# A change to a kernel

A Trainium2 kernel in raw Bass. Each change is traced through the code before it is run; then its result is given, and at the end why.

## The inputs

From the reference program:

~~~python
kernel_name = 'mk_gnn_ffn_d1_gnn_r32_0107b0'
~~~

The reference program's inputs, by name, type and shape:

~~~text
x: float32 [625, 256]
src: int32 [20000]
dst: int32 [20000]
L0_gnn_W0: float32 [512, 256]
L0_gnn_b0: float32 [256]
L0_gnn_W1: float32 [512, 256]
L0_gnn_b1: float32 [256]
L0_gnn_W2: float32 [512, 256]
L0_gnn_b2: float32 [256]
L0_gnn_Wf: float32 [1024, 256]
L0_gnn_bf: float32 [256]
L0_ffn_Wg: float32 [256, 8]
L0_ffn_bg: float32 [8]
L0_ffn_W1: float32 [8, 256, 512]
L0_ffn_b1: float32 [8, 512]
L0_ffn_W2: float32 [8, 512, 256]
L0_ffn_b2: float32 [8, 256]
~~~

## The kernel

This version passes the check below. Parts that the changes do not touch are left out, as marked.

~~~python
import concourse.bass as bass
from concourse import mybir
from contextlib import ExitStack
import numpy as np
NODES = 625
EDGES = 20000
D = 256
LEVELS = 3
EXPERTS = 8
HID = 512
EPS = 1e-5
P = 128
NT = -(-NODES // P)
NPAD = NT * P
LAST = NODES - (NT - 1) * P
KC = D // P
HC = HID // P
EP = 125
ET = EDGES // EP
EH = 2
EQ = ET // EH
assert EP * ET == EDGES and EQ * EH == ET and EQ <= P
CT = 4
UNITS = ET // CT
UNROLL = 8
RING = 4
TURNS = UNITS // UNROLL
PANES = 4
TURN_W = (9, 10, 13, 17, 19)
CHUNKS = UNROLL + 2 * (UNITS - UNROLL)
KSLOT = NT * max(TURN_W) * CT
SPLIT = 3 * P
SPLIT_CHUNK = UNROLL + 2 * (UNITS - 2 * UNROLL)
def chunks_of(u):
    if u < UNROLL:
        return [(u, 0, CT)]
    k = UNROLL + 2 * (u - UNROLL)
    return [(k, 0, CT // 2), (k + 1, CT // 2, CT // 2)]
def chunks_before(u):
    return chunks_of(u)[0][0] if u < UNITS else CHUNKS
def turn_of_chunk(k):
    return 0 if k < UNROLL else 1 + (k - UNROLL) // (2 * UNROLL)
WD = 36
GRING = 2
AW = NPAD + WD
MAX_PASSES = -(-NODES // WD)
LOW = 32
KEY = 1024
assert 2 * CT * EP < 4096
assert GRING * NT * WD * CT <= RING * KSLOT
WARM_GATE, WARM_ROUTE, WARM_GATHER = 6, 22, 14
ROUND = float(2 ** 30)
NOT_PICKED = 4096.0
MAX_TILES = (2 * NODES + EXPERTS * (P - 1)) // P
MAX_PAIRS = MAX_TILES // 2
SLOT_TILES = 2 * (MAX_PAIRS + 2)
SPARE = NODES
FIXED = -(-2 * NODES // P)
AHEAD = 5
assert FIXED % 4 == 2 and SPARE + P <= NPAD + P
def build(nc, x, src, dst, W, B, Wf, bf, Wg, bg, W1, b1, W2, b2, out):
    f32, f32r = mybir.dt.float32, mybir.dt.float32r
    bf16, i32, i16, u32 = mybir.dt.bfloat16, mybir.dt.int32, mybir.dt.int16, mybir.dt.uint32
    ALU = mybir.AluOpType
    ACT = mybir.ActivationFunctionType
    AX = mybir.AxisListType
    ds = bass.ds
    ctx = ExitStack()
    with ctx:
        def sb(name, shape, dt, scope=ctx):
            return scope.enter_context(nc.sbuf_tensor(name, shape, dt))
        def sem(name):
            return ctx.enter_context(nc.semaphore(name))
# ... lines 74 to 91 left out
        x2_rows = nc.dram_tensor("x2_rows", (NPAD + P, D), f32, kind="Internal").ap()
# ... lines 93 to 143 left out
        ffn = ExitStack()
# ... lines 145 to 163 left out
        slot_1 = sb("slot_1", [P, 2, NT], f32, ffn)
        slot_i = sb("slot_i", [P, 2, NT], i32, ffn)
        tile_pos_i = sb("tile_pos_i", [P, 2, 2, NT], i32, ffn)
        tile_pos = sb("tile_pos", [P, 2, 2, NT], bf16, ffn)
        place_0 = sb("place_0", [P, NT], f32, ffn)
        place_1 = sb("place_1", [P, NT], f32, ffn)
        from_1 = sb("from_1", [P, 2, NT], f32, ffn)
        in_1 = sb("in_1", [P, 2, NT], f32, ffn)
        in_tile = sb("in_tile", [P, 2, SLOT_TILES, NT], bf16, ffn)
        tile_start = sb("tile_start", [1, SLOT_TILES], f32, ffn)
        tile_no = sb("tile_no", [P, SLOT_TILES], bf16, ffn)
        row_part = sb("row_part", [P, 2, NT], bf16, ffn)
        iota_pos = sb("iota_pos", [P, P, 2 * NT], bf16, ffn)
        hot_place = sb("hot_place", [P, P, 2 * NT], bf16, ffn)
        row_in_tile = sb("row_in_tile", [P, 2, 2, SLOT_TILES, NT], bf16, ffn)
        spare_row = sb("spare_row", [P, 1], f32, ffn)
        unused = sb("unused", [P, SLOT_TILES], f32, ffn)
        row_high = sb("row_high", [P, SLOT_TILES], f32, ffn)
        row_1 = sb("row_1", [P, SLOT_TILES], f32, ffn)
        row_of = sb("row_of", [P, SLOT_TILES], i32, ffn)
        past = sb("past", [1, SLOT_TILES, EXPERTS], f32, ffn)
        owner = sb("owner", [1, SLOT_TILES + 1], f32, ffn)
        owner_i = sb("owner_i", [1, SLOT_TILES + 1], i32, ffn)
        pairs_i = sb("pairs_i", [1, 2], i32, ffn)
        iota_p = sb("iota_p", [P, P], f32, ffn)
        hot_slot = sb("hot_slot", [P, 2, NT, P], f32, ffn)
        x2_f = sb("x2_f", [P, NT, D], f32, ffn)
        xg = sb("xg", [P, FIXED + 2, D], f32, ffn)
        row_put = sb("row_put", [P, 2], i32, ffn)
        row_get = sb("row_get", [P, 2], i32, ffn)
        xt = sb("xt", [P, KC, 2 * P], f32, ffn)
        h_pre = sb("h_pre", [P, 2, HID], f32, ffn)
        h_act = sb("h_act", [P, 2, HID], f32, ffn)
        h_t = sb("h_t", [P, HC, P], f32, ffn)
        warm = sb("warm", [P, NT], f32, ffn)
        y_sb = sb("y_sb", [P, 4, D], f32, ffn)
        ffn.close()
        bank = [ctx.enter_context(nc.psum_tensor(f"bank{i}", [P, 512], f32)) for i in range(2)]
        cnt_ps = ctx.enter_context(nc.psum_tensor("cnt_ps", [P, 1024], f32))
        bank += [cnt_ps[:, 0:512], cnt_ps[:, 512:1024]]
        bank += [ctx.enter_context(nc.psum_tensor("bank4", [P, 512], f32))]
        g_ps = [ctx.enter_context(nc.psum_tensor(f"g_ps{i}", [P, 512], f32)) for i in range(3)]
        def g_tile(t):
            return g_ps[t // 2][:, (t % 2) * D:(t % 2) * D + D]
# ... lines 208 to 284 left out
        xc_t_ready = sem("xc_t_ready")
        score_ps = sem("score_ps")
        both_ready = sem("both_ready")
        prefix_ps = sem("prefix_ps")
        hot_ready = sem("hot_ready")
        gathered = sem("gathered")
        x2_f_done = sem("x2_f_done")
        x2_stored = sem("x2_stored")
        get_taken = sem("get_taken")
        put_taken = sem("put_taken")
        x_got = [sem(f"x_got{b}") for b in range(FIXED + 2)]
        x_t_done = sem("x_t_done")
        scattered = sem("scattered")
        xt_ready = sem("xt_ready")
        up_done = sem("up_done")
        pre_ready = sem("pre_ready")
        act_ready = sem("act_ready")
        t_done = sem("t_done")
        h_t_ready = sem("h_t_ready")
        down_done = sem("down_done")
        y_ready = sem("y_ready")
        experts_ready = sem("experts_ready")
        row_pairs_ready = sem("row_pairs_ready")
        row_ps = sem("row_ps")
        rows_ready = sem("rows_ready")
        pool_turn = sem("pool_turn")
        x1_stored = sem("x1_stored")
        all_scattered = sem("all_scattered")
        block = ctx.enter_context(nc.Block())
        x_rows = x[0:(NT - 1) * P, :].rearrange("(t p) d -> p t d", p=P)
        HALVES = [(0, 3 * P), (3 * P, NPAD)]
        Z_OUT = [(h, c) for h in range(2) for c in range(KC)]
        def part(i):
            (h, c) = Z_OUT[i]
            return slice(*HALVES[h]), c
        def xn_bank(i):
            (a, b) = HALVES[Z_OUT[i][0]]
            return (bank[2], bank[3], bank[4], g_ps[0])[i][:, 0:b - a]
        def z_bank(i):
            return bank[i][:, 0:HALVES[Z_OUT[i][0]][1] - HALVES[Z_OUT[i][0]][0]]
        def own0_bank(i):
            (a, b) = HALVES[Z_OUT[i][0]]
            return (g_ps[0], bank[4])[i % 2][:, 0:b - a]
        def ys_bank(l, t):
            return bank[(4, 2, 3, 2, 3)[t] if l == 0 else (4, 2, 3)[t % 3]][:, 0:D]
        COLS = [slice(0, SPLIT), slice(SPLIT, NPAD)]
        def gather_ps(h):
            return (bank[0], g_ps[1])[h][:, 0:D].rearrange("p (k s) -> p k s", k=KC)
        def pairs(eng):
            return eng.value_load(pairs_i[0:1, 0:1], min_val=1, max_val=MAX_PAIRS - FIXED // 2)
        def odd_tile(eng):
            return eng.value_load(pairs_i[0:1, 1:2], min_val=0, max_val=1)
        def experts_of(kind, a, b):
            _, ids = nc.values_load_multi_w_load_instructions(
                owner_i[0:1, a:b], engines=(kind,), min_val=0, max_val=EXPERTS - 1,
                skip_runtime_bounds_check_because="a count of at most EXPERTS, cut to EXPERTS - 1 just above")
            return ids
        def xc_bank(t):
            return (bank[0], bank[1], g_ps[0], g_ps[1], bank[0])[t][:, 0:D]
        def up_bank(s):
            return (bank[1], g_ps[0])[s % 2]
        def expert_of(eng, s):
            return eng.value_load(owner_i[0:1, ds(s, 1)], min_val=0, max_val=EXPERTS - 1)
        def pane(k):
            return (bank[0], bank[1], g_ps[1], g_ps[2])[k % PANES][:, 0:NT * TURN_W[turn_of_chunk(k)]]
        def hot_keys(u, n=1):
            w, r = TURN_W[u // UNROLL], u % RING
            slots = hot_key[:].rearrange("p (r f) -> p r f", r=RING)
            return slots[:, r:r + n, 0:NT * w * CT].rearrange("p r (w i) -> p r w i", i=CT)
        def turn_keys(g):
            o = NT * sum(TURN_W[:g]) * CT
            return key_tables[:, o:o + NT * TURN_W[g] * CT].rearrange("p (n w i) -> p n w i", n=NT, i=CT)
        iota_key = key_tables[:, 0:NT * WD * CT].rearrange("p (f i) -> p f i", i=CT)
        gen_span = diag[:, 0:2, 0:UNITS]
        gen_width, gen_base_i = over[:, 0:UNITS], base_i[:, 0:UNITS]
        needed, widest, passes = flags[:, 0:MAX_PASSES], flags[:, CHUNKS:CHUNKS + 1], meta[:]
        def gen_keys():
            return hot_key[:, 0:GRING * NT * WD * CT].rearrange("p (r w i) -> p r w i", r=GRING, i=CT)
        def gen_pane(c):
            return bank[c % 2][:, 0:NT * WD].rearrange("p (n w) -> p n w", n=NT)
        def pass_count(eng):
            return eng.value_load(passes_i[0:1, 0:1], min_val=1, max_val=MAX_PASSES)
        def general(eng):
            return eng.value_load(meta_i[0:1, 0:1], min_val=0, max_val=1)
        def gen_start(eng, c):
            return eng.value_load(gen_base_i[0:1, ds(c, 1)], min_val=0, max_val=NPAD)
        def edge_cols(a):
            return bank[3 + a][0:EP, 0:ET].rearrange("p (j q) -> p q j", j=EH)
        def span_cols(a):
            return (bank[2], g_ps[0])[a][:, 0:EQ]
        @block.sync
        def _(sp):
            def load_weights(l):
                if l < LEVELS:
                    sp.dma_start(w_stage[:, 0:2, :, :],
                                 W[l].rearrange("(h k p) d -> p h k d", h=2, k=KC)).then_inc(w_in[l], 16)
                sp.dma_start(w_stage[:, 2, :, :],
                             Wf[l * D:(l + 1) * D, :].rearrange("(k p) d -> p k d", k=KC)).then_inc(w_in[l], 16)
            sp.dma_start(dst_nat[:], dst.rearrange("(q j e) -> q j e", j=EH, e=EP)).then_inc(dst_in, 16)
            sp.dma_start(src_nat[:], src.rearrange("(q j e) -> q j e", j=EH, e=EP)).then_inc(src_in, 16)
            sp.wait_ge(x_zeroed, 1)
            sp.dma_start(x_sb[:, 0:NT - 1, :], x_rows).then_inc(x_in, 16)
            sp.dma_start(x_sb[0:LAST, NT - 1, :], x[(NT - 1) * P:NODES, :]).then_inc(x_in, 16)
            load_weights(0)
            sp.wait_ge(b_zeroed, 1)
            for i, b in enumerate(B + [bf]):
                for row in (i, LOW + i):
                    sp.dma_start(b_rows[row:row + 1, :], b.unsqueeze(0)).then_inc(small_in, 16)
            sp.dma_start(b0_col[:], B[0].rearrange("(k p) -> p k", k=KC), allow_slow_non_contiguous=True)\
                .then_inc(b0_in, 16)
            sp.dma_start(wg_sb[:], Wg.rearrange("(k p) e -> p k e", k=KC)).then_inc(ffn_w_in, 16)
            sp.dma_start(bg_bc[:], bg.partition_broadcast(P)).then_inc(ffn_w_in, 16)
            for e in range(EXPERTS):
                sp.dma_start(w1_sb[:, e, :, :], W1[e].rearrange("(k p) h -> p k h", k=KC)).then_inc(ffn_w_in, 16)
                sp.dma_start(w2_sb[:, e, :, :], W2[e].rearrange("(k p) d -> p k d", k=HC)).then_inc(ffn_w_in, 16)
            for l in range(1, LEVELS + 1):
                sp.wait_ge(w_split, l)
                load_weights(l)
                if l == 2:
                    sp.wait_ge(g_added, 1)
                    sp.wait_ge(ut_ready, 4)
                    sp.wait_ge(consts, 9)
                    for e in range(EXPERTS):
                        sp.dma_start(b1_bc[:, e, :], b1[e].partition_broadcast(P)).then_inc(b1_in, 16)
                    sp.dma_start(b2_bc[:], b2.rearrange("e d -> (e d)").partition_broadcast(P)
                                 .rearrange("p (e d) -> p e d", e=EXPERTS)).then_inc(b2_in, 16)
            sp.wait_ge(x1_ready, NT)
            sp.dma_start(out[0:(NT - 1) * P, :].rearrange("(t p) d -> p t d", p=P), x1_sb[:, 0:NT - 1, :])\
                .then_inc(x1_stored, 16)
            sp.dma_start(out[(NT - 1) * P:NODES, :], x1_sb[0:LAST, NT - 1, :]).then_inc(x1_stored, 16)
            sp.dma_start(out[SPARE:, :], x1_sb[:, 0, :]).then_inc(x1_stored, 16)
            sp.wait_ge(x2_f_done, NT)
            sp.dma_start(x2_rows[0:NPAD, :].rearrange("(t p) d -> p t d", p=P), x2_f[:]).then_inc(x2_stored, 16)
            sp.dma_start(x2_rows[NPAD:, :], x2_f[:, 0, :]).then_inc(x2_stored, 16)
            sp.wait_ge(experts_ready, 2)
            more = pairs(sp)
            is_odd = odd_tile(sp)
            for h in range(2):
                sp.wait_ge(x_got[h], more * 16 + 16)
            sp.wait_ge(scattered, more * 32 + is_odd * 16 + FIXED * 16)
            sp.sem_inc(all_scattered, 1)
        @block.gpsimd
        def _(pool):
            n = [0]
            def chain(ins):
                n[0] += 1
                ins.then_inc(pool_chain, 1)
                pool.wait_ge(pool_chain, n[0])
            pool.memset(x_sb[:, NT - 1, :], 0.0).then_inc(x_zeroed, 1)
            chain(pool.memset(ident[:], 0.0))
            pool.affine_select(out=ident[:], in_=ident[:], compare_op=ALU.not_equal, fill=1.0, base=0,
                               pattern=[[-1, P]], channel_multiplier=1).then_inc(consts, 1)
            pool.iota(count_lo[:], pattern=[[1, P]], base=0, channel_multiplier=0,
                      allow_small_or_imprecise_dtypes=True).then_inc(consts, 1)
            pool.iota(count_key[:], pattern=[[KEY, NT], [1, max(TURN_W)]], base=0, channel_multiplier=0,
                      allow_small_or_imprecise_dtypes=True).then_inc(consts, 1)
            pool.memset(ones_sq[:].bitcast(f32), 1.0).then_inc(consts, 1)
# ... lines 442 to 447 left out
            pool.memset(ones_bf[:], 1.0).then_inc(consts, 1)
            pool.iota(steps[:], pattern=[[WD, MAX_PASSES]], base=0, channel_multiplier=0,
                      allow_small_or_imprecise_dtypes=True).then_inc(consts, 1)
            pool.memset(a_f[:], 0.0).then_inc(a_zeroed, 1)
            chain(pool.memset(tri_bf[:], 0.0))
            pool.affine_select(out=tri_bf[:], in_=tri_bf[:], compare_op=ALU.is_ge, fill=1.0, base=0,
                               pattern=[[-1, P]], channel_multiplier=1).then_inc(consts, 1)
            pool.wait_ge(consts, 1)
            chain(pool.tensor_tensor(row_mask[:], ident[:, 0:LEVELS + 1], ident[:, LOW:LOW + LEVELS + 1], ALU.add))
# ... lines 457 to 463 left out
            chain(pool.tensor_tensor(shift[:], mv[:, :, 0], rstd[:], ALU.mult))
            pool.tensor_scalar(shift[:], shift[:], -1.0, None, ALU.mult).then_inc(rstd_ready, 1)
            pool.wait_ge(small_in, 16 * 2 * (LEVELS + 1))
            chain(pool.tensor_copy(b_split[:], b_rows[:]))
# ... lines 468 to 470 left out
            for l in range(1, LEVELS):
                pool.tensor_tensor(b_level[:, l - 1, :], b_split[:].bitcast(f32),
                                   row_mask[:, l:l + 1].broadcast_to((P, D)), ALU.mult).then_inc(b_ready, 1)
            def split_weights(l):
                r = l % 2
# ... lines 476 to 492 left out
                pool.wait_ge(pool_chain, n[0])
                pool.sem_inc(w_split, 1)
            pool.wait_ge(span_read, 2)
            pool.wait_ge(max_read, 2)
# ... lines 497 to 501 left out
            pool.tensor_scalar(flags[:, 2 * CHUNKS - 2:], lo[:, SPLIT_CHUNK:SPLIT_CHUNK + 2], -1.0,
                               float(SPLIT - 1), ALU.mult, ALU.add).then_inc(flagged, 1)
            pool.wait_ge(a_added, 2 * NT)
            pool.iota(iota_key.rearrange("p (n w) i -> p n w i", n=NT),
                      pattern=[[KEY, NT], [1, WD], [0, CT]], base=0, channel_multiplier=0,
                      allow_small_or_imprecise_dtypes=True).then_inc(consts, 1)
            split_weights(1)
            for l in range(2, LEVELS + 1):
                split_weights(l)
            pool.wait_ge(x1_ready, NT)
            small = dict(allow_small_or_imprecise_dtypes=True)
            pool.iota(iota_e[:], pattern=[[0, NT], [1, EXPERTS]], base=0, channel_multiplier=0, **small)\
                .then_inc(ffn_consts, 1)
            pool.memset(round_off[:], -ROUND).then_inc(ffn_consts, 1)
            pool.memset(slot_end[:], 0.0).then_inc(ffn_consts, 1)
            pool.wait_ge(ffn_consts, 3)
            pool.affine_select(out=iota_e[:], in_=iota_e[:], compare_op=ALU.is_ge, fill=-1.0, base=NODES - 1,
                               pattern=[[-P, NT], [0, EXPERTS]], channel_multiplier=-1).then_inc(ffn_consts, 1)
            pool.iota(iota_p[:], pattern=[[1, P]], base=1, channel_multiplier=0, **small).then_inc(ffn_consts, 1)
            pool.iota(tile_start[:], pattern=[[P, SLOT_TILES]], base=0, channel_multiplier=0, **small)\
                .then_inc(ffn_consts, 1)
            pool.iota(tile_no[:], pattern=[[1, SLOT_TILES]], base=1, channel_multiplier=0, **small).then_inc(ffn_consts, 1)
            pool.iota(row_part[:, 0, :], pattern=[[1, NT]], base=0, channel_multiplier=0, **small).then_inc(ffn_consts, 1)
            pool.iota(row_part[:, 1, :], pattern=[[0, NT]], base=1, channel_multiplier=1, **small).then_inc(ffn_consts, 1)
            pool.iota(spare_row[:], pattern=[[0, 1]], base=SPARE + 1, channel_multiplier=1, **small).then_inc(ffn_consts, 1)
            pool.iota(iota_pos[:], pattern=[[1, P], [0, 2 * NT]], base=0, channel_multiplier=0, **small)\
                .then_inc(ffn_consts, 1)
            pool.wait_ge(rows_ready, 1)
            pool.wait_ge(x2_stored, 32)
            def gather(b, rows):
                pool.indirect_dma_start(
                    out=xg[:, b, :], out_offset=None, in_=x2_rows,
                    in_offset=bass.IndirectOffsetOnAxis(ap=rows, axis=0)).then_inc(x_got[b], 16)
            def scatter(b, rows):
                pool.indirect_dma_start(
                    out=out, out_offset=bass.IndirectOffsetOnAxis(ap=rows, axis=0),
                    in_=y_sb[:, b, :], in_offset=None, compute_op=ALU.add).then_inc(scattered, 16)
            for s in range(2, AHEAD):
                gather(s, row_of[:, s:s + 1])
            pool.wait_ge(x1_stored, 48)
            for s in range(FIXED):
                if s:
                    pool.wait_ge(scattered, s * 16)
                pool.wait_ge(y_ready, s + 1)
                scatter(s % 4, row_of[:, s:s + 1])
                if AHEAD + s < FIXED + 4:
                    gather((AHEAD + s) % (FIXED + 2), row_of[:, AHEAD + s:AHEAD + s + 1])
            more = pairs(pool)
            is_odd = odd_tile(pool)
            def next_put(s, h):
                pool.tensor_copy(row_put[:, h:h + 1], row_of[:, ds(s, 1)]).then_inc(put_taken, 1)
            def late_scatter(s, h, n_late):
                pool.wait_ge(put_taken, n_late)
                pool.wait_ge(y_ready, s + 1)
                pool.wait_ge(scattered, s * 16)
                pool.sem_inc(pool_turn, 1)
                scatter(2 + h, row_put[:, h:h + 1])
            pool.tensor_copy(row_put[:, 0:1], row_of[:, FIXED:FIXED + 1]).then_inc(put_taken, 1)
            with pool.Fori(0, more) as p:
                for h in range(2):
                    s = p * 2 + (FIXED + h)
                    late_scatter(s, h, p * 2 + (h + 1))
                    next_put(s + 1, 1 - h)
                    pool.wait_ge(x_t_done, s + 1)
                    pool.tensor_copy(row_get[:, h:h + 1], row_of[:, ds(s + 4, 1)]).then_inc(get_taken, 1)
                    pool.wait_ge(get_taken, p * 2 + (h + 1))
                    pool.sem_inc(pool_turn, 1)
                    gather(h, row_get[:, h:h + 1])
            with pool.If(is_odd > 0):
                late_scatter(more * 2 + FIXED, 0, more * 2 + 1)
        @block.scalar
        def _(act):
            act.wait_ge(consts, 1)
            act.activation(std[:], ident[:, 0:NT], ACT.Sqrt)
            act.activation(a_hi[:, 2:, :], ident[:, 0:1].unsqueeze(2).broadcast_to((P, NT - 2, AW)), ACT.Copy,
                           scale=0.0).then_inc(a_zeroed, 1)
            def key_table(g):
                w = TURN_W[g]
                act.copy(turn_keys(g), count_key[:, :, 0:w].unsqueeze(3).broadcast_to((P, NT, w, CT)))\
                    .then_inc(tables, 1)
            act.wait_ge(consts, 2)
            act.copy(iota_lo[:], count_lo[:].unsqueeze(2).broadcast_to((P, P, CT))).then_inc(tables, 1)
# ... lines 584 to 592 left out
            def chunk_starts(a):
                _, starts = nc.values_load_multi_w_load_instructions(
                    base_i[0:1, a:a + 8], engines=(mybir.EngineType.Activation,), min_val=0, max_val=NODES - 1,
                    skip_runtime_bounds_check_because="the least of a chunk's node numbers, which are below NODES")
                return starts
            def write_pair(g, a, starts):
                for k in (a, a + 1):
                    act.wait_ge(pane_done, k + 1)
                    if k >= 2:
                        act.wait_ge(a_written, k - 1)
                    act.copy((a_hi, a_f)[k % 2][:, :, ds(starts[k - a], TURN_W[g])],
                             pane(k).rearrange("p (n w) -> p n w", n=NT)).then_inc(a_written, 1)
            def write_chunks(g, a, b):
                for a in range(a, b, 8):
                    starts = chunk_starts(a)
                    for k in range(a, a + 8, 2):
                        write_pair(g, k, starts[k - a:k - a + 2])
# ... lines 610 to 615 left out
            def xn_row(t):
                act.activation(xn[:, t, :], x_sb[:, t, :], ACT.Identity, bias=shift[:, t:t + 1], scale=rstd[:, t:t + 1])\
                    .then_inc(xn_ready, 1)
            def w_upper(i):
                act.copy(w_hi[:, 0, :, i * D:(i + 1) * D], w_stage[:, (1, 0, 2)[i], :, :]).then_inc(w_hi_done, 1)
            def ht_upper(i):
                (h, c) = Z_OUT[i]
                act.wait_ge(xn_t_done, i + 1)
                a, b = HALVES[h]
                act.copy(ht_hi[:, c, a:b], xn_bank(i)).then_inc(ht_hi_done, 1)
            def own0_out(i):
                cols, c = part(i)
                act.wait_ge(own0_ps, i + 1)
                act.activation(z0[:, c, cols], own0_bank(i), ACT.Identity, bias=b0_col[:, c:c + 1])\
                    .then_inc(own0_ready, 1)
            def ys_upper(l, t):
                act.wait_ge(ys_done, l * NT + t + 1)
                if l == 0:
                    act.copy(ys_hi[:, t, :], ys_bank(l, t)).then_inc(ys_hi_done, 1)
                else:
                    act.activation(ys_hi[:, t, :], ys_bank(l, t), ACT.Copy, scale=rdeg_col[:, t:t + 1])\
                        .then_inc(ys_hi_done, 1)
# ... lines 638 to 656 left out
            def write_units(g, u):
                starts = chunk_starts(chunks_before(u))
                for j in range(2):
                    write_pair(g, chunks_before(u) + 2 * j, starts[2 * j:2 * j + 2])
                return starts[4:]
            def write_rest(g, u, starts):
                for j in range(2):
                    write_pair(g, chunks_before(u) + 2 * j, starts[2 * j:2 * j + 2])
# ... lines 665 to 681 left out
            own0_out(3)
            def gen_write_turn(turn, g):
                for c in range(UNROLL):
                    start = gen_start(act, g * UNROLL + c)
                    act.wait_ge(gen_written, turn * UNROLL + (c + 2))
                    act.wait_ge(gen_done, turn * UNROLL + (c + 1))
                    act.copy(a_f[:, :, ds(start, WD)], gen_pane(c)).then_inc(gen_written, 1)
            act.wait_ge(meta_ready, 1)
            with act.If(general(act) > 0):
# ... lines 691 to 725 left out
            def x_transposed(s, h):
                act.wait_ge(x_t_done, s - 1)
                act.copy(xt[:, :, h * P:(h + 1) * P], bank[0][:, 0:D].rearrange("p (k s) -> p k s", k=KC))\
                    .then_inc(xt_ready, 1)
            def gelu(s, h):
                act.wait_ge(pre_ready, s + 1)
                act.activation(h_act[:, h, :], h_pre[:, h, :], ACT.Gelu).then_inc(act_ready, 1)
            def h_transposed(s):
                act.wait_ge(t_done, s + 1)
                act.copy(h_t[:], bank[2].rearrange("p (k s) -> p k s", k=HC)).then_inc(h_t_ready, 1)
            def x_gathered(h):
                act.wait_ge(gathered, h + 1)
                act.copy(xt[:, :, h * P:(h + 1) * P], gather_ps(h)).then_inc(xt_ready, 1)
# ... lines 739 to 759 left out
        def _(dve):
            n = [0]
            def mark(ins):
                n[0] += 1
                ins.then_inc(vec, 1)
            def wait_marked():
                dve.wait_ge(vec, n[0])
            def chain(ins):
                mark(ins)
                wait_marked()
# ... lines 770 to 780 left out
            def read_span(a, op, done):
                dve.tensor_reduce(span_bc[:, a, 0:UNROLL], span_cols(a)[:, 0:2 * UNROLL].rearrange("p (c h) -> p c h", h=2),
                                  AX.X, op).then_inc(done, 1)
                dve.tensor_copy(span_bc[:, a, UNROLL:], span_cols(a)[:, 2 * UNROLL:]).then_inc(done, 1)
            def relative_keys(t0, c0, c1):
                n_i = CT if c0 == 0 else CT // 2
                q0, q1 = t0 // EH, (t0 + (c1 - c0) * n_i) // EH
                rel = edge_rel[:, 1, t0:t0 + (c1 - c0) * n_i].rearrange("p (c q j) -> p c q j", c=c1 - c0, j=EH)
                key = edge_cols(1)[:, q0:q1, :].rearrange("p (c q) j -> p c q j", c=c1 - c0)
                lo = span_bc[0:EP, 0, c0:c1].unsqueeze(2).unsqueeze(3).broadcast_to((EP, c1 - c0, n_i // EH, EH))
                dve.tensor_tensor(rel, key, lo, ALU.subtract).then_inc(edge_col_done, 1)
# ... lines 792 to 828 left out
            chain(last)
            dve.tensor_scalar(var_eps[:], mv[:, :, 1], EPS, None, ALU.add).then_inc(var_ready, 1)
            dve.wait_ge(tables, 3)
            dve.wait_ge(edge_col_done, 3)
# ... lines 833 to 861 left out
            chain(dve.tensor_reduce(meta[:], flags[:], AX.X, ALU.max))
            dve.tensor_scalar(meta_i[:], meta[:], 0.0, None, ALU.is_ge).then_inc(meta_ready, 1)
            def ys_lower(l, t):
                dve.wait_ge(ys_hi_done, l * NT + t + 1)
                if l == 0:
                    dve.tensor_tensor(ys_lo[:, t, :], ys_bank(l, t), ys_hi[:, t, :].bitcast(f32),
                                      ALU.subtract).then_inc(ys_ready, 1)
                else:
                    dve.scalar_tensor_tensor(ys_lo[:, t, :], ys_bank(l, t), rdeg_col[:, t:t + 1],
                                             ys_hi[:, t, :].bitcast(f32), ALU.mult, ALU.subtract)\
                        .then_inc(ys_ready, 1)
            def add_halves(h, ready):
                dve.wait_ge(a_written, ready)
                for u in range(NT):
                    dve.tensor_tensor(a_hi[:, u, COLS[h]], a_hi[:, u, COLS[h]].bitcast(f32), a_f[:, u, COLS[h]],
                                      ALU.add).then_inc(a_added, 1)
# ... lines 878 to 892 left out
            def gen_windows():
                dve.tensor_tensor(edge_rel[:, 1, :].rearrange("p (c i) -> p c i", i=CT),
                                  edge_key[:].rearrange("p (c i) -> p c i", i=CT),
                                  gen_span[0:EP, 0, :].unsqueeze(2).broadcast_to((EP, UNITS, CT)), ALU.subtract)
                dve.tensor_copy(gen_base_i, gen_span[0:1, 0, :]).then_inc(gen_base, 1)
            def gen_hot_turn(turn, g):
                dve.tensor_copy(edge_turn[:], edge_rel[:, :, ds(g * (UNROLL * CT), UNROLL * CT)])\
                    .then_inc(gen_turn, 1)
                dve.wait_ge(gen_turn, turn + 1)
                for c in range(0, UNROLL, GRING):
                    dve.wait_ge(gen_free, turn * UNROLL + (c + GRING))
                    pair = edge_turn[:, :, c * CT:(c + GRING) * CT].rearrange("p a (c i) -> p a c i", i=CT)
                    dve.tensor_tensor(hot_lo[:, 0:GRING, :, :],
                                      iota_lo[0:EP].unsqueeze(1).broadcast_to((EP, GRING, P, CT)),
                                      pair[:, 0].unsqueeze(2).broadcast_to((EP, GRING, P, CT)), ALU.is_equal)
                    dve.tensor_tensor(gen_keys(),
                                      iota_key[0:EP].unsqueeze(1).broadcast_to((EP, GRING, NT * WD, CT)),
                                      pair[:, 1].unsqueeze(2).broadcast_to((EP, GRING, NT * WD, CT)), ALU.is_equal)\
                        .then_inc(gen_hot, GRING)
                dve.wait_ge(gen_hot, turn * UNROLL + UNROLL)
            with dve.If(general(dve) > 0):
                for a, op in ((0, ALU.min), (1, ALU.max)):
# ... lines 915 to 922 left out
                dve.wait_ge(gen_step, 6)
                dve.tensor_scalar(needed, steps[:], widest, None, ALU.is_le).then_inc(gen_step, 1)
                dve.wait_ge(gen_step, 7)
                dve.tensor_reduce(passes, needed, AX.X, ALU.add).then_inc(gen_step, 1)
# ... lines 927 to 946 left out
            def scale_own0(i):
                cols, c = part(i)
                dve.wait_ge(own0_ready, i + 1)
                dve.tensor_tensor(z0[:, c, cols], z0[:, c, cols], cnt_f[:, cols], ALU.mult).then_inc(own0_scaled, 1)
            def add_gathered(i):
                cols, c = part(i)
                dve.wait_ge(own0_scaled, i + 1)
                dve.wait_ge(z_done, i + 1)
                dve.tensor_tensor(z0[:, c, cols], z0[:, c, cols], z_bank(i), ALU.add).then_inc(z0_ready, 1)
            def ut_lower(l, i):
                cols, c = part(i)
                dve.wait_ge(ut_hi_done, 4 * l + i + 1)
                dve.scalar_tensor_tensor(ut_lo[:, c, cols], z0[:, c, cols] if l == 0 else z_bank(i), 0.0,
                                         ut_hi[:, c, cols].bitcast(f32), ALU.max, ALU.subtract).then_inc(ut_ready, 1)
# ... lines 961 to 987 left out
            for t in range(NT):
                same_bank = [u for u in range(NT) if u // 2 == t // 2]
                dve.wait_ge(g_done, same_bank[-1] + 1)
                dve.scalar_tensor_tensor(x1_sb[:, t, :], g_tile(t), rdeg_col[:, t:t + 1], x1_sb[:, t, :],
                                         ALU.mult, ALU.add).then_inc(x1_ready, 1)
                if t == same_bank[-1]:
                    dve.wait_ge(x1_ready, t + 1)
# ... lines 995 to 999 left out
            chain(last)
            dve.tensor_scalar(var_eps[:], mv[:, :, 1], EPS, None, ALU.add).then_inc(var_ready, 1)
            tokens = (P, NT, EXPERTS)
            dve.wait_ge(sum_ps, 1)
# ... lines 1004 to 1014 left out
            mark(dve.tensor_tensor(score[:], bank[4][:, 0:NT * EXPERTS].rearrange("p (t e) -> p t e", t=NT), mean_sum[:],
                                   ALU.subtract))
            dve.tensor_scalar(rstd[:], rstd_half[:], 2.0, None, ALU.mult).then_inc(shift_ready, 1)
            dve.scalar_tensor_tensor(shift[:], mv[:, :, 0], -2.0, rstd_half[:], ALU.mult, ALU.mult).then_inc(shift_ready, 1)
            wait_marked()
            chain(dve.tensor_tensor(score[:], score[:], bias_std[:], ALU.add))
# ... lines 1021 to 1044 left out
            def one_hot(h, place, a, b):
                dve.tensor_tensor(hot_slot[:, h, a:b, :], iota_p[:].unsqueeze(1).broadcast_to((P, b - a, P)),
                                  place[:, a:b].unsqueeze(2).broadcast_to((P, b - a, P)), ALU.is_equal)\
                    .then_inc(hot_ready, 1)
# ... lines 1049 to 1074 left out
            def add_b1(s, h, e):
                dve.wait_ge(up_done, s + 1)
                dve.tensor_tensor(h_pre[:, h, :], up_bank(h)[:, :], b1_bc[:, ds(e, 1), :], ALU.add).then_inc(pre_ready, 1)
            def add_b2(s, b, e):
                dve.wait_ge(down_done, s + 1)
                dve.tensor_tensor(y_sb[:, b, :], bank[3][:, 0:D], b2_bc[:, ds(e, 1), :], ALU.add).then_inc(y_ready, 1)
            dve.wait_ge(experts_ready, 2)
            e_of = experts_of(mybir.EngineType.DVE, 0, 2)
# ... lines 1083 to 1090 left out
            mark(dve.tensor_tensor(in_tile[:], tile_pos[:, 0].unsqueeze(2).broadcast_to(spread),
                                   tile_no[:].unsqueeze(1).unsqueeze(3).broadcast_to(spread), ALU.is_equal))
            dve.tensor_tensor(hot_place[:], iota_pos[:],
                              tile_pos[:, 1].rearrange("p k t -> p (k t)").unsqueeze(1).broadcast_to((P, P, 2 * NT)),
                              ALU.is_equal).then_inc(row_pairs_ready, 1)
            wait_marked()
            parts_of = (P, 2, 2 * SLOT_TILES, NT)
            dve.tensor_tensor(row_in_tile[:].rearrange("p c k s t -> p c (k s) t"),
                              in_tile[:].rearrange("p k s t -> p (k s) t").unsqueeze(1).broadcast_to(parts_of),
                              row_part[:].unsqueeze(2).broadcast_to(parts_of), ALU.mult).then_inc(row_pairs_ready, 1)
            e_of = e_of + experts_of(mybir.EngineType.DVE, 2, FIXED + 1)
            dve.wait_ge(row_ps, 1)
            high, low = bank[4][:, 0:SLOT_TILES], bank[4][:, SLOT_TILES:2 * SLOT_TILES]
            mark(dve.tensor_scalar(row_high[:], high, float(P), -1.0, ALU.mult, ALU.add))
            mark(dve.tensor_scalar(unused[:], low, 0.0, spare_row[:], ALU.is_equal, ALU.mult))
            wait_marked()
            mark(dve.tensor_tensor(row_1[:], row_high[:], low, ALU.add))
            wait_marked()
            dve.tensor_tensor(row_of[:], row_1[:], unused[:], ALU.add).then_inc(rows_ready, 1)
            add_b1(1, 1, e_of[1])
            dve.wait_ge(b2_in, 16)
            for s in range(FIXED):
                if s:
                    dve.wait_ge(act_ready, s)
                    add_b1(s + 1, (s + 1) % 2, e_of[s + 1])
                if s >= 4:
                    dve.wait_ge(scattered, 16 * (s - 3))
                add_b2(s, s % 4, e_of[s])
            more = pairs(dve)
            with dve.Fori(0, more) as p:
                for h in range(2):
                    s = p * 2 + (FIXED + h)
                    e_up = expert_of(dve, s + 1)
                    e_down = expert_of(dve, s)
                    dve.wait_ge(act_ready, s)
                    add_b1(s + 1, 1 - h, e_up)
                    dve.wait_ge(scattered, s * 16 - 16)
                    add_b2(s, 2 + h, e_down)
            with dve.If(odd_tile(dve) > 0):
                s = more * 2 + FIXED
                dve.wait_ge(scattered, s * 16 - 16)
                add_b2(s, 2, expert_of(dve, s))
        @block.tensor
        def _(pe):
            def exact3(out_, lhs, rhs, first, last):
                (lh, ll), (rh, rl) = lhs, rhs
                pe.matmul(out_, lh, rh, start=first, stop=False, skip_group_check=True)
                pe.matmul(out_, lh, rl, start=False, stop=False, skip_group_check=True)
                return pe.matmul(out_, ll, rh, start=False, stop=last, skip_group_check=True)
            def keep_clock(n):
                for _ in range(n):
                    pe.matmul(bank[3][:, 0:P], ones_bf[:], ones_bf[:], start=True, stop=True)
            pe.wait_ge(consts, 4)
# ... lines 1144 to 1151 left out
            def ys_product(l, t):
                r, cols, o = l % 2, slice(t * P, (t + 1) * P), ys_bank(l, t)
                (hi, lo) = (ht_hi, ht_lo) if l == 0 else (ut_hi, ut_lo)
                for k in range(KC):
                    last = exact3(o, (hi[:, k, cols], lo[:, k, cols]),
                                  (w_hi[:, r, k, 0:D], w_lo[:, r, k, 0:D]), k == 0, k == KC - 1)
                last.then_inc(ys_done, 1)
            def own0_product(i):
                cols, c = part(i)
                m = slice(D + c * P, D + (c + 1) * P)
                for k in range(KC):
                    last = exact3(own0_bank(i), (w_hi[:, 0, k, m], w_lo[:, 0, k, m]),
                                  (ht_hi[:, k, cols], ht_lo[:, k, cols]), k == 0, k == KC - 1)
                last.then_inc(own0_ps, 1)
            def g_product(l, t, hi, lo, first=False):
                r, cols = l % 2, slice(t * P, (t + 1) * P)
                for k in range(KC):
                    last = exact3(g_tile(t), (hi[:, k, cols], lo[:, k, cols]),
                                  (w_hi[:, r, k, 2 * D:], w_lo[:, r, k, 2 * D:]), first and t % 2 == 0 and k == 0,
                                  l in (0, LEVELS) and k == KC - 1)
                return last
            def sum_unit(u):
                if u % 2 == 0:
                    pe.wait_ge(hot_made, u + 2)
                for k, i0, n_i in chunks_of(u):
                    if k >= PANES:
                        pe.wait_ge(a_written, k - PANES + 1)
                    for i in range(i0, i0 + n_i):
                        last = pe.matmul(pane(k), hot_lo[:, u % RING, :, i], hot_keys(u)[:, 0, :, i],
                                         start=i == i0, stop=i == i0 + n_i - 1, skip_group_check=True)
                    last.then_inc(pane_done, 1)
            def sum_turn(g):
                for u in range(g * UNROLL, (g + 1) * UNROLL):
                    sum_unit(u)
# ... lines 1186 to 1205 left out
            def sum_pair(u):
                sum_unit(u)
                sum_unit(u + 1)
# ... lines 1209 to 1231 left out
            own0_product(3)
            def gen_sum_turn(turn, g):
                for c in range(UNROLL):
                    start = gen_start(pe, g * UNROLL + c)
                    pe.wait_ge(gen_written, turn * UNROLL + (c + 1))
                    if c % GRING == 0:
                        pe.wait_ge(gen_hot, turn * UNROLL + (c + GRING))
                    for i in range(CT):
                        last = pe.matmul(bank[c % 2][:, 0:NT * WD], hot_lo[:, c % GRING, :, i],
                                         gen_keys()[:, c % GRING, :, i], start=i == 0, stop=False, skip_group_check=True)
                    last.then_inc(gen_free, 1)
                    pe.wait_ge(gen_written, turn * UNROLL + (c + 2))
                    pe.matmul(gen_pane(c), ident[:], a_f[:, :, ds(start, WD)], start=False, stop=True,
                              skip_group_check=True).then_inc(gen_done, 1)
# ... lines 1246 to 1258 left out
            def degrees(ones, a_t):
                for u in range(NT):
                    pe.wait_ge(a_added, NT + u + 1)
                    for cols in parts:
                        last = pe.matmul(cnt_ps[:, cols], ones, a_t[:, u, cols], start=u == 0, stop=u == NT - 1,
                                         skip_group_check=True)
                last.then_inc(cnt_done, 1)
# ... lines 1266 to 1270 left out
            def gathered_sum(i, y_parts, a_t, first):
                cols, c = part(i)
                m = slice(c * P, (c + 1) * P)
                for u in range(NT):
                    for y in y_parts:
                        step = pe.matmul(z_bank(i), y[:, u, m], a_t[:, u, cols],
                                         start=first and u == 0 and y is y_parts[0],
                                         stop=u == NT - 1 and y is y_parts[-1], skip_group_check=True)
                step.then_inc(z_done, 1)
            def own_part(l, i, bias, cnt):
                cols, c = part(i)
                m = slice(c * P, (c + 1) * P)
                pe.matmul(z_bank(i), bias[:, l - 1, m], cnt[:, cols], start=True, stop=False, skip_group_check=True)
                for k in range(KC):
                    exact3(z_bank(i), (w_hi[:, l % 2, k, D + c * P:D + (c + 1) * P],
                                       w_lo[:, l % 2, k, D + c * P:D + (c + 1) * P]),
                           (ut_hi[:, k, cols], ut_lo[:, k, cols]), False, False)
            def add_h(l):
                for t in range(NT):
                    step = g_product(l, t, ut_hi, ut_lo, l == 1)
                step.then_inc(g_added, 1)
# ... lines 1292 to 1342 left out
            def x1_transposes(t):
                pe.wait_ge(x1_ready, t + 1)
                for k in range(KC):
                    last = pe.transpose(xc_bank(t)[:, k * P:(k + 1) * P], x1_sb[:, t, k * P:(k + 1) * P], ident[:])
                last.then_inc(xc_t_ps, 1)
            def gate(t):
                pe.wait_ge(xc_t_ready, t + 1)
                o = bank[4][:, t * EXPERTS:(t + 1) * EXPERTS]
                for k in range(KC):
                    last = pe.matmul(o, xc_t[:, k, t * P:(t + 1) * P], wg_sb[:, k, :], start=k == 0, stop=k == KC - 1,
                                     skip_group_check=True)
                return last
# ... lines 1355 to 1377 left out
            def gather(h):
                for t in range(NT):
                    if t in (0, 3):
                        pe.wait_ge(hot_ready, 3 if h else 1 + t // 3)
                    for k in range(KC):
                        last = pe.matmul(gather_ps(h)[:, k, :], x2_f[:, t, k * P:(k + 1) * P], hot_slot[:, h, t, :],
                                         start=t == 0 and k == 0, stop=t == NT - 1, skip_group_check=True)
                last.then_inc(gathered, 1)
            def up(s, h, e):
                pe.wait_ge(xt_ready, s + 1)
                for k in range(KC):
                    last = pe.matmul(up_bank(h)[:, :], xt[:, k, h * P:(h + 1) * P], w1_sb[:, ds(e, 1), k, :],
                                     start=k == 0, stop=k == KC - 1)
                last.then_inc(up_done, 1)
            def transpose_x(b, n_got):
                pe.wait_ge(x_got[b], n_got * 16)
                for k in range(KC):
                    last = pe.transpose(bank[0][:, k * P:(k + 1) * P], xg[:, b, k * P:(k + 1) * P], ident[:])
                last.then_inc(x_t_done, 1)
            def transpose_h(s, h):
                pe.wait_ge(act_ready, s + 1)
                for k in range(HC):
                    last = pe.transpose(bank[2][:, k * P:(k + 1) * P], h_act[:, h, k * P:(k + 1) * P], ident[:])
                last.then_inc(t_done, 1)
            def down(s, e):
                pe.wait_ge(h_t_ready, s + 1)
                for k in range(HC):
                    last = pe.matmul(bank[3][:, 0:D], h_t[:, k, :], w2_sb[:, ds(e, 1), k, :], start=k == 0,
                                     stop=k == HC - 1)
                last.then_inc(down_done, 1)
# ... lines 1408 to 1448 left out
_INS = ["x", "src", "dst"] + [f"L0_gnn_{n}" for n in ("W0", "b0", "W1", "b1", "W2", "b2", "Wf", "bf")] \
    + [f"L0_ffn_{n}" for n in ("Wg", "bg", "W1", "b1", "W2", "b2")]
def kernel(**inputs):
# ... lines 1452 to 1455 left out
    for name in _INS:
        a = np.ascontiguousarray(inputs[name])
        arrays[f"in_{name}"] = a
        ap[name] = nc.dram_tensor(f"in_{name}", a.shape, mybir.dt.from_np(a.dtype), kind="ExternalInput").ap()
    out = nc.dram_tensor("out_rows", (SPARE + P, D), mybir.dt.float32, kind="ExternalOutput").ap()
# ... lines 1461 to 1467 left out
~~~

## The check

Each version is built for the chip and then run in the instruction-level simulator with its race detector on. The run must end, and the outputs must be finite and agree with the reference within bounds. A version can fail by a data race, a semaphore race, a deadlock, NaN or inf, wrong values, a read of memory that it has not written, or a refusal by the build. The simulator fills memory that was never written with NaN and refuses most reads of bytes that still belong to an earlier tile.

## Change 1, to the kernel above

~~~diff
--- before.py
+++ after.py
@@ -185,6 +185,9 @@
         owner = sb("owner", [1, SLOT_TILES + 1], f32, ffn)
         owner_i = sb("owner_i", [1, SLOT_TILES + 1], i32, ffn)
         pairs_i = sb("pairs_i", [1, 2], i32, ffn)
+        turn_base = sb("turn_base", [1, SLOT_TILES], f32, ffn)
+        same_expert = sb("same_expert", [1, SLOT_TILES], f32, ffn)
+        turn_i = sb("turn_i", [1, SLOT_TILES], i32, ffn)
         iota_p = sb("iota_p", [P, P], f32, ffn)
         hot_slot = sb("hot_slot", [P, 2, NT, P], f32, ffn)
         x2_f = sb("x2_f", [P, NT, D], f32, ffn)
@@ -294,7 +297,10 @@
         put_taken = sem("put_taken")
         x_got = [sem(f"x_got{b}") for b in range(FIXED + 2)]
         x_t_done = sem("x_t_done")
-        scattered = sem("scattered")
+        scattered = [sem(f"scattered{h}") for h in range(2)]
+        turn_base_ready = sem("turn_base_ready")
+        same_ready = sem("same_ready")
+        turn_ready = sem("turn_ready")
         xt_ready = sem("xt_ready")
         up_done = sem("up_done")
         pre_ready = sem("pre_ready")
@@ -343,6 +349,8 @@
             return (bank[0], bank[1], g_ps[0], g_ps[1], bank[0])[t][:, 0:D]
         def up_bank(s):
             return (bank[1], g_ps[0])[s % 2]
+        def other_turn(eng, s):
+            return eng.value_load(turn_i[0:1, ds(s, 1)], min_val=16, max_val=16 * SLOT_TILES)
         def expert_of(eng, s):
             return eng.value_load(owner_i[0:1, ds(s, 1)], min_val=0, max_val=EXPERTS - 1)
         def pane(k):
@@ -421,7 +429,8 @@
             is_odd = odd_tile(sp)
             for h in range(2):
                 sp.wait_ge(x_got[h], more * 16 + 16)
-            sp.wait_ge(scattered, more * 32 + is_odd * 16 + FIXED * 16)
+            sp.wait_ge(scattered[0], more * 16 + is_odd * 16 + FIXED // 2 * 16)
+            sp.wait_ge(scattered[1], more * 16 + FIXED // 2 * 16)
             sp.sem_inc(all_scattered, 1)
         @block.gpsimd
         def _(pool):
@@ -526,41 +535,52 @@
             pool.iota(spare_row[:], pattern=[[0, 1]], base=SPARE + 1, channel_multiplier=1, **small).then_inc(ffn_consts, 1)
             pool.iota(iota_pos[:], pattern=[[1, P], [0, 2 * NT]], base=0, channel_multiplier=0, **small)\
                 .then_inc(ffn_consts, 1)
+            pool.iota(turn_base[:].rearrange("p (k h) -> p k h", h=2), pattern=[[16, SLOT_TILES // 2], [16, 2]], base=0,
+                      channel_multiplier=0, **small).then_inc(turn_base_ready, 1)
             pool.wait_ge(rows_ready, 1)
             pool.wait_ge(x2_stored, 32)
             def gather(b, rows):
                 pool.indirect_dma_start(
                     out=xg[:, b, :], out_offset=None, in_=x2_rows,
                     in_offset=bass.IndirectOffsetOnAxis(ap=rows, axis=0)).then_inc(x_got[b], 16)
-            def scatter(b, rows):
+            def scatter(h, b, rows):
                 pool.indirect_dma_start(
                     out=out, out_offset=bass.IndirectOffsetOnAxis(ap=rows, axis=0),
-                    in_=y_sb[:, b, :], in_offset=None, compute_op=ALU.add).then_inc(scattered, 16)
+                    in_=y_sb[:, b, :], in_offset=None, compute_op=ALU.add).then_inc(scattered[h], 16)
             for s in range(2, AHEAD):
                 gather(s, row_of[:, s:s + 1])
             pool.wait_ge(x1_stored, 48)
             for s in range(FIXED):
-                if s:
-                    pool.wait_ge(scattered, s * 16)
+                if s == 3:
+                    pool.wait_ge(turn_ready, 1)
+                    turns = [other_turn(pool, v) for v in range(3, FIXED)]
+                if s >= 2:
+                    pool.wait_ge(scattered[s % 2], s // 2 * 16)
+                if s in (1, 2):
+                    pool.wait_ge(scattered[1 - s % 2], 16)
+                elif s:
+                    pool.wait_ge(scattered[1 - s % 2], turns[s - 3])
                 pool.wait_ge(y_ready, s + 1)
-                scatter(s % 4, row_of[:, s:s + 1])
+                scatter(s % 2, s % 4, row_of[:, s:s + 1])
                 if AHEAD + s < FIXED + 4:
                     gather((AHEAD + s) % (FIXED + 2), row_of[:, AHEAD + s:AHEAD + s + 1])
             more = pairs(pool)
             is_odd = odd_tile(pool)
             def next_put(s, h):
                 pool.tensor_copy(row_put[:, h:h + 1], row_of[:, ds(s, 1)]).then_inc(put_taken, 1)
-            def late_scatter(s, h, n_late):
+            def late_scatter(s, h, n_late, n_pairs):
+                turn = other_turn(pool, s)
                 pool.wait_ge(put_taken, n_late)
                 pool.wait_ge(y_ready, s + 1)
-                pool.wait_ge(scattered, s * 16)
+                pool.wait_ge(scattered[h], n_pairs * 16 + FIXED // 2 * 16)
+                pool.wait_ge(scattered[1 - h], turn)
                 pool.sem_inc(pool_turn, 1)
-                scatter(2 + h, row_put[:, h:h + 1])
+                scatter(h, 2 + h, row_put[:, h:h + 1])
             pool.tensor_copy(row_put[:, 0:1], row_of[:, FIXED:FIXED + 1]).then_inc(put_taken, 1)
             with pool.Fori(0, more) as p:
                 for h in range(2):
                     s = p * 2 + (FIXED + h)
-                    late_scatter(s, h, p * 2 + (h + 1))
+                    late_scatter(s, h, p * 2 + (h + 1), p)
                     next_put(s + 1, 1 - h)
                     pool.wait_ge(x_t_done, s + 1)
                     pool.tensor_copy(row_get[:, h:h + 1], row_of[:, ds(s + 4, 1)]).then_inc(get_taken, 1)
@@ -568,7 +588,7 @@
                     pool.sem_inc(pool_turn, 1)
                     gather(h, row_get[:, h:h + 1])
             with pool.If(is_odd > 0):
-                late_scatter(more * 2 + FIXED, 0, more * 2 + 1)
+                late_scatter(more * 2 + FIXED, 0, more * 2 + 1, more)
         @block.scalar
         def _(act):
             act.wait_ge(consts, 1)
@@ -1108,13 +1128,19 @@
             wait_marked()
             dve.tensor_tensor(row_of[:], row_1[:], unused[:], ALU.add).then_inc(rows_ready, 1)
             add_b1(1, 1, e_of[1])
+            dve.tensor_tensor(same_expert[:, 1:], owner[:, 1:SLOT_TILES], owner[:, 0:SLOT_TILES - 1], ALU.is_equal)\
+                .then_inc(same_ready, 1)
+            dve.wait_ge(turn_base_ready, 1)
+            dve.wait_ge(same_ready, 1)
+            dve.scalar_tensor_tensor(turn_i[:, 1:], same_expert[:, 1:], -16.0, turn_base[:, 1:], ALU.mult, ALU.add)\
+                .then_inc(turn_ready, 1)
             dve.wait_ge(b2_in, 16)
             for s in range(FIXED):
                 if s:
                     dve.wait_ge(act_ready, s)
                     add_b1(s + 1, (s + 1) % 2, e_of[s + 1])
                 if s >= 4:
-                    dve.wait_ge(scattered, 16 * (s - 3))
+                    dve.wait_ge(scattered[s % 2], 16 * (s // 2 - 1))
                 add_b2(s, s % 4, e_of[s])
             more = pairs(dve)
             with dve.Fori(0, more) as p:
@@ -1124,11 +1150,11 @@
                     e_down = expert_of(dve, s)
                     dve.wait_ge(act_ready, s)
                     add_b1(s + 1, 1 - h, e_up)
-                    dve.wait_ge(scattered, s * 16 - 16)
+                    dve.wait_ge(scattered[h], p * 16 + FIXED // 2 * 16)
                     add_b2(s, 2 + h, e_down)
             with dve.If(odd_tile(dve) > 0):
                 s = more * 2 + FIXED
-                dve.wait_ge(scattered, s * 16 - 16)
+                dve.wait_ge(scattered[0], more * 16 + FIXED // 2 * 16)
                 add_b2(s, 2, expert_of(dve, s))
         @block.tensor
         def _(pe):
~~~

### Trace

1. Hunks in order.
 a. Three `[1, SLOT_TILES]` buffers in the `ffn` scope: `turn_base`, `same_expert`, `turn_i`. They shift `iota_p` and the later buffers.
 b. `scattered` becomes a pair of semaphores by tile parity. `turn_base_ready`, `same_ready` and `turn_ready` are new.
 c. `other_turn` loads `turn_i[s]` as a register.
 d. The sync engine's final wait is split by parity.
 e. Pool gets an iota into `turn_base`. `scatter` takes a parity. The fixed loop and `late_scatter` wait on both semaphores, one of them with a loaded value.
 f. DVE computes `same_expert` and `turn_i`.
 g. The DVE waits before `add_b2` are split by parity, for `y_sb` reuse.

2. Constants. FIXED = ceil(1250/128) = 10. MAX_TILES = (1250 + 1016)//128 = 17, MAX_PAIRS = 8, SLOT_TILES = 20, and `more` lies in 1..3. The largest late s is 10 + 6 = 16, inside 20 columns.

3. New values. The iota gives 16k + 16h at s = 2k + h: s=3 gives 32, s=10 gives 80, s=11 gives 96. Scatters of the other parity before s number 1, 2 at s=1, 3 and 5, 6 at s=10, 11, so the base means "all of them". `scalar_tensor_tensor` with -16.0 takes off one when `owner[s] == owner[s-1]`. The least value loaded is s=3 with 32 - 16 = 16, which meets `min_val=16`. Column 0 of `same_expert` and `turn_i` is never written and never loaded.

4. Who writes what the new DVE operations read? `owner` is computed on lines left out. Its integer copy is loaded after `experts_ready` reached 2, earlier on the same engine. `turn_base` is covered by `dve.wait_ge(turn_base_ready, 1)`, and `same_expert` by `same_ready`. Pool loads `turn_i` after `turn_ready`. All inputs start on partition 0 in SBUF, so no quadrant difference arises, and small fp32 numbers convert to i32 exactly.

5. Can the fixed loop hang? s=0 waits for nothing on the pair. s=1 waits `scattered[0] >= 16`. s=2 waits both at 16. s=3 waits `turn_ready`, which DVE raises before its own loop and without needing a scatter. s=9 waits `scattered[1] >= 64` (1, 3, 5, 7) and `scattered[0] >= 80` or 64. All these increments belong to earlier issues, so no cycle appears.

6. Can a wait be met by mixed increments? Each parity issues its next scatter only after `s // 2 * 16` of its own semaphore, or after `n_pairs * 16 + 80` late. One DMA per semaphore is in flight, so every multiple of 16 means complete landing. The sync totals are 5 + more + odd even tiles and 5 + more odd tiles, which match the issues.

7. `y_sb` reuse. s=4 waits `scattered[0] >= 16` (tile 0, the same slot). s=9 waits `scattered[1] >= 48` (tiles 1, 3, 5), and slot 1 last held tile 5. Late s=10 in slot 2 waits `scattered[0] >= 80`, so tile 8 and also tile 6 are done. s=12 waits 96, so tile 10 is done. The odd tail at 2·more + 10 waits (more + 5)·16, the previous even tile. The slots are protected.

8. Do two overlapping scatters touch the same output rows? Two tiles of one expert hold different nodes. Unused places go to row SPARE + p: `row_1` is -1 and `unused` is SPARE + 1 + p. Only an expert's last tile has those, so a preceding tile of that expert is full. Tiles beyond the real ones would share spare rows; `more` is at least 1, so with only 10 real tiles, tiles 10 and 11 would both add to all spare rows. With about 156 tokens per expert most experts need two tiles, so that case is unlikely. Whether a checker separates scattered rows by value is not shown.

9. What else relied on the old `scattered >= s * 16`? The offsets. `late_scatter` reads `row_put[:, h:h + 1]`, and directly afterwards `next_put(s + 1, 1 - h)` rewrites the other column, which scatter s-1 uses. In the old code tile s was issued only after s-1 had fully landed, so the column was free.

10. First late pair by hand, p=0, h=0: s=10. Scatter 10 reads `row_put[:, 0:1]` and is issued. `next_put(11, 1)` writes column 1, which no earlier DMA used. Then h=1: s=11. If `owner[11] == owner[10]`, the loaded turn is 96 - 16 = 80, which tiles 0, 2, 4, 6 and 8 already meet. `scattered[1] >= 80` speaks of tile 9 and earlier. Scatter 11 is issued, then `next_put(12, 0)` writes `row_put[:, 0:1]` by `pool.tensor_copy`. Is scatter 10 known to be complete there?

11. Other waits that could order it. `put_taken >= 2` counts copies only. `y_ready >= 12` comes from DVE, whose add for tile 11 waited on `scattered[1] >= 80`, not tile 10. The preceding `x_t_done` and `get_taken` waits concern gathers. `pool_turn` is incremented by Pool itself before the scatter, so it is no completion. Nothing orders scatter 10's read of column 0 before that write. A middle trip is alike: s=12 with the owner of 11 waits turn 80 on `scattered[1]`, and `next_put(13, 1)` overwrites the offsets of tile 11.

12. Might the offset read end at issue? The Trainium skill (DMA page) says descriptors are generated on a pair of Q7 cores, and ordering for a kernel author is the completion semaphore; the GPSIMD page says consecutive Pool instructions are no barrier between cores. The column spans 128 partitions. The printed code keeps two columns and rewrites only the one whose DMA had completed. `row_get` is likewise rewritten only after `x_t_done >= s + 1`, which implies the older gather into that bank landed. Issue therefore cannot stand for the end of the read.

13. Is equality met by the data? Eight experts share 1250 places. With 14 to 16 tiles, tiles 10 onward belong to roughly the last three experts, two tiles each, so an equal neighbouring pair at s >= 11 is almost certain. A pair at 9/10 alone would be harmless, because tile 9 uses `row_of`.

14. Space grows by 240 bytes per partition before padding, which is small. The iota into `turn_base` stands after `x1_ready`, like its neighbours; the aliasing of shifted buffers rests on lines left out.

15. Weighing. Counts, slots and semaphores agree, and no hang shows. The lost protection of `row_put` is met first, in the late loop as soon as two neighbouring tiles share an expert. Concurrent accumulates on `out` are a second, less certain conflict of the same kind. The forecast is a data race; a pass would need the offset read to count as finished at issue.

Verdict before the run: it fails with a data race (chance of passing: 17 in 100).

### Result

The version failed with a data race.

~~~text
RaceCondition: Single-core race (core 0)
WRITE(row_put) without proper synchronization with prior op READ(row_put) that updates scattered0 to 96, but this WRITE only waited on scattered0 >= 80.
Prior Instruction I-479 :  PL DMACopy out=[dt.float32@out_rows_set:[[256, 753], [1, 256]]] in=[dt.float32@y_sb_set+512:[[1024, 128], [1, 256]], dt.int32@row_put_set:[[2, 128], [1, 1]], R[Pool_last_index_477]] queue=qPoolDynamic mode=Copy oob_is_err=True cce_op=AluOpType.add single_packet=False ant_dge_precooked=False  update:S[scattered0]+=16
Current Instruction I-521 :  PL TensorCopy out=[dt.int32@row_put_set:[[2, 128], [1, 1]]] in=[dt.int32@row_of_set:R[Pool_tmp_524][[20, 128], [1, 1]]]  update:S[put_taken]++1
~~~

## Trying a fix

Step 10 found it: the prior DMACopy is scatter 10, raising `scattered0` to 96; the TensorCopy is `next_put(12, 0)`, covered only to 80, the loaded turn. The copy needs scatter s-1 landed; waiting there leaves the scatters' overlap intact, and covers both columns.

~~~diff
--- before.py
+++ after.py
@@ -582,4 +582,5 @@
                     s = p * 2 + (FIXED + h)
                     late_scatter(s, h, p * 2 + (h + 1), p)
+                    pool.wait_ge(scattered[1 - h], p * 16 + (FIXED // 2 + h) * 16)
                     next_put(s + 1, 1 - h)
                     pool.wait_ge(x_t_done, s + 1)
~~~

At p=0 the new waits ask 80 of `scattered[1]` (tile 9) and 96 of `scattered[0]` (tile 10); each trip adds 16. Those scatters are already issued, and the next increment of that semaphore follows in Pool order, so neither hang nor semaphore race is expected. Scatter s still goes out before the wait. Overlapping accumulates on `out` in later trips remain a risk, though the first run got past scatter 11 without a complaint there. Chance of passing: 88 in 100.

The patched version passed the check.

The pass confirms that the new wait closes the reported pair; it was not run on a chip. The patch cures the reported fault and still lets scatters s-1 and s of one expert be in flight together. It gives up some overlap, because the `row_get` copy and `gather(h, ...)` now also stand behind scatter s-1. Neither needs that wait, so the wait and `next_put` could stand after the gather.

## Why change 1 failed

The rule, as the check applies it in the message: an indirect DMA's read of its offsets counts as ended only with its completion semaphore. Before the change, `pool.wait_ge(scattered, s * 16)` made tile s-1 land before tile s was issued, which also protected the column that `next_put` rewrites.

For a chip the case is unclear. The Trainium skill (DMA page) makes the completion semaphore the author's ordering, while a wait on `get_taken`, raised by a later Pool copy that all cores must finish, stands between the pair.

The trace in hindsight. The forecast of a data race was right, and steps 10 and 11 decided it. Step 13's "With 14 to 16 tiles" was a guess about the data; the result settles only that tile 11 shared tile 10's expert. Step 11's "Nothing orders" and step 12's doubt, whether the offset read ends at issue, are settled for the checker only. The concurrent adds to spare rows that step 8 raises, when just 10 tiles are real, stay possible in the patched version; its pass shows no trouble for this input. Step 14's aliasing still rests on left-out lines.

To carry over. When a wait on an earlier DMA is relaxed so that two can be in flight, check each buffer that wait also guarded, for an indirect DMA the offset columns as well as the data slots, against the smallest count that the new waits can ask for.
